# A change to a kernel

A Trainium2 kernel in Tile for eight cores. Each change is traced through the code before it is run; then its result is given, and at the end why.

## The reference

~~~python
import numpy as np
import jax
import jax.numpy as jnp
def _softmax(x, axis=-1):
    return jax.nn.softmax(x, axis=axis)
def _gelu(x):
    return jax.nn.gelu(x, approximate=True)
def _silu(x):
    return jax.nn.silu(x)
def _sigmoid(x):
    return jax.nn.sigmoid(x)
def _layernorm(x, axis=-1, eps=1e-05):
    m = jnp.mean(x, axis=axis, keepdims=True)
    v = jnp.var(x, axis=axis, keepdims=True)
    return (x - m) / jnp.sqrt(v + eps)
def _scatter_add(tgt, idx, src, axis=0):
    return tgt.at[idx].add(src)
def _segment_sum(src, seg, n):
    return jax.ops.segment_sum(src, seg, n)
kernel_name = 'mk_sandwich_d1_jaxref_r8_cba5d4'
def setup_float32(seed: int=0):
    np.random.seed(seed)
    _w = jnp.asarray
    def _L0_attn_setup():
        import jax, jax.numpy as jnp
        import numpy as np
        from math import sqrt
        N_HEAD = 16
        def _reference_tuple_inner(x, Wq_w, Wdkv_w, Wuk_w, Wuv_w, Wo_w):
            B, T, C = x.shape
            nh = N_HEAD
            hs = C // nh
            nl = Wdkv_w.shape[0]
            k_eff = (Wq_w.T @ Wuk_w).reshape(nh, hs, nl)
            v_eff = jnp.transpose((Wuv_w.T @ Wo_w.T).reshape(nl, nh, hs), (1, 0, 2))
            c_kv = x @ Wdkv_w.T
            q = (x @ Wq_w.T).reshape(B, T, nh, hs).transpose(0, 2, 1, 3)
            q_lat = jnp.einsum('bhts,hsl->bhtl', q, k_eff)
            attn = jnp.einsum('bhtl,bkl->bhtk', q_lat, c_kv) / sqrt(hs)
            causal = jnp.tril(jnp.ones((T, T), dtype=bool))
            attn = jnp.where(causal[None, None], attn, -jnp.inf)
            attn = jax.nn.softmax(attn, axis=-1)
            y_lat = jnp.einsum('bhtk,bkl->bhtl', attn, c_kv)
            y = jnp.einsum('bhtl,hld->bhtd', y_lat, v_eff)
            y = y.transpose(0, 2, 1, 3).reshape(B, T, C)
            return (y, c_kv)
        key = jax.random.key(0)
        ks = jax.random.split(key, 6)
        B, T, C, NL = (2, 256, 256, 64)
        s = 0.02
        return {'x': jax.random.normal(ks[0], (B, T, C), jnp.float32), 'Wq_w': jax.random.normal(ks[1], (C, C), jnp.float32) * s, 'Wdkv_w': jax.random.normal(ks[2], (NL, C), jnp.float32) * s, 'Wuk_w': jax.random.normal(ks[3], (C, NL), jnp.float32) * s, 'Wuv_w': jax.random.normal(ks[4], (C, NL), jnp.float32) * s, 'Wo_w': jax.random.normal(ks[5], (C, C), jnp.float32) * s}
    _L0_attn_in = _L0_attn_setup()
    def _L0_ffn_setup():
        import jax, jax.numpy as jnp
        import numpy as np
        B, S, D, I, E, K = (4, 128, 256, 128, 8, 2)
        key = jax.random.key(0)
        ks = jax.random.split(key, 7)
        def w(k, shape, fan_in):
            return jax.random.normal(k, shape, dtype=jnp.float32) * fan_in ** (-0.5)
        return {'hidden_states': jax.random.normal(ks[0], (B, S, D), dtype=jnp.float32), 'router_w': w(ks[1], (D, E), D), 'gate_up_w': w(ks[2], (E, D, 2 * I), D), 'down_w': w(ks[3], (E, I, D), I), 'shared_gate_w': w(ks[4], (D, I), D), 'shared_up_w': w(ks[5], (D, I), D), 'shared_down_w': w(ks[6], (I, D), I)}
    _L0_ffn_in = _L0_ffn_setup()
    _d = {'L0_attn_x': _L0_attn_in['x'], 'L0_attn_Wq_w': _L0_attn_in['Wq_w'], 'L0_attn_Wdkv_w': _L0_attn_in['Wdkv_w'], 'L0_attn_Wuk_w': _L0_attn_in['Wuk_w'], 'L0_attn_Wuv_w': _L0_attn_in['Wuv_w'], 'L0_attn_Wo_w': _L0_attn_in['Wo_w'], 'L0_ffn_router_w': _L0_ffn_in['router_w'], 'L0_ffn_gate_up_w': _L0_ffn_in['gate_up_w'], 'L0_ffn_down_w': _L0_ffn_in['down_w'], 'L0_ffn_shared_gate_w': _L0_ffn_in['shared_gate_w'], 'L0_ffn_shared_up_w': _L0_ffn_in['shared_up_w'], 'L0_ffn_shared_down_w': _L0_ffn_in['shared_down_w']}
    _x0 = _d['L0_attn_x']
    _d['L0_attn_x'] = jax.random.normal(jax.random.fold_in(jax.random.key(0), 1), (16, 256, 256), dtype=_x0.dtype)
    del _x0
    return _d
def reference_float32(L0_attn_x, L0_attn_Wq_w, L0_attn_Wdkv_w, L0_attn_Wuk_w, L0_attn_Wuv_w, L0_attn_Wo_w, L0_ffn_router_w, L0_ffn_gate_up_w, L0_ffn_down_w, L0_ffn_shared_gate_w, L0_ffn_shared_up_w, L0_ffn_shared_down_w):
    def _L0_attn_ref(x, Wq_w, Wdkv_w, Wuk_w, Wuv_w, Wo_w):
        import jax, jax.numpy as jnp
        import numpy as np
        from math import sqrt
        N_HEAD = 16
        def _reference_tuple_inner(x, Wq_w, Wdkv_w, Wuk_w, Wuv_w, Wo_w):
            B, T, C = x.shape
            nh = N_HEAD
            hs = C // nh
            nl = Wdkv_w.shape[0]
            k_eff = (Wq_w.T @ Wuk_w).reshape(nh, hs, nl)
            v_eff = jnp.transpose((Wuv_w.T @ Wo_w.T).reshape(nl, nh, hs), (1, 0, 2))
            c_kv = x @ Wdkv_w.T
            q = (x @ Wq_w.T).reshape(B, T, nh, hs).transpose(0, 2, 1, 3)
            q_lat = jnp.einsum('bhts,hsl->bhtl', q, k_eff)
            attn = jnp.einsum('bhtl,bkl->bhtk', q_lat, c_kv) / sqrt(hs)
            causal = jnp.tril(jnp.ones((T, T), dtype=bool))
            attn = jnp.where(causal[None, None], attn, -jnp.inf)
            attn = jax.nn.softmax(attn, axis=-1)
            y_lat = jnp.einsum('bhtk,bkl->bhtl', attn, c_kv)
            y = jnp.einsum('bhtl,hld->bhtd', y_lat, v_eff)
            y = y.transpose(0, 2, 1, 3).reshape(B, T, C)
            return (y, c_kv)
        return _reference_tuple_inner(x, Wq_w, Wdkv_w, Wuk_w, Wuv_w, Wo_w)[0]
    def _L0_ffn_ref(hidden_states, router_w, gate_up_w, down_w, shared_gate_w, shared_up_w, shared_down_w):
        import jax, jax.numpy as jnp
        import numpy as np
        B, S, D, I, E, K = (4, 128, 256, 128, 8, 2)
        Bb, Ss, Dd = hidden_states.shape
        x = hidden_states.reshape(-1, Dd)
        T = x.shape[0]
        shared = jax.nn.silu(x @ shared_gate_w) * (x @ shared_up_w) @ shared_down_w
        logits = x @ router_w
        top_val, top_idx = jax.lax.top_k(logits, K)
        probs = jnp.zeros_like(logits).at[jnp.arange(T)[:, None], top_idx].set(jax.nn.sigmoid(top_val))
        xin = probs.T[:, :, None] * x[None]
        gu = jnp.einsum('etd,edf->etf', xin, gate_up_w)
        gate, up = jnp.split(gu, 2, axis=-1)
        h = jax.nn.silu(gate) * up
        expert_out = jnp.einsum('eti,eid->etd', h, down_w)
        combined = shared + expert_out.sum(axis=0)
        return combined.reshape(Bb, Ss, Dd)
    x = L0_attn_x
    x = x + _layernorm(_L0_attn_ref(_layernorm(x, axis=-1), L0_attn_Wq_w, L0_attn_Wdkv_w, L0_attn_Wuk_w, L0_attn_Wuv_w, L0_attn_Wo_w), axis=-1)
    x = x + _layernorm(_L0_ffn_ref(_layernorm(x, axis=-1), L0_ffn_router_w, L0_ffn_gate_up_w, L0_ffn_down_w, L0_ffn_shared_gate_w, L0_ffn_shared_up_w, L0_ffn_shared_down_w), axis=-1)
    return x
_drawn_inputs = setup_float32
def setup_float32(seed=0):
    import zlib
    import numpy as np
    out = dict(_drawn_inputs(seed))
    spreads = {}
    factors = {'L0_attn_Wq_w': 2.977, 'L0_attn_Wuk_w': 2.742}
    for name, (base, spread) in spreads.items():
        noise = np.random.default_rng([zlib.crc32(name.encode()), seed]).standard_normal(out[name].shape)
        drawn = base * np.exp(spread * noise) if base else spread * noise
        out[name] = jnp.asarray(drawn.astype(out[name].dtype))
    for name, factor in factors.items():
        out[name] = (out[name] * factor).astype(out[name].dtype)
    return out
def setup_inputs():
    return {k: jnp.asarray(v).astype(jnp.bfloat16) for k, v in setup_float32(0).items()}
def reference(**inputs):
    out = reference_float32(**{k: v.astype(jnp.float32) for k, v in inputs.items()})
    return jax.tree.map(lambda v: v.astype(jnp.bfloat16), out)
~~~

## The kernel

This version passes the check below.

~~~python
import concourse.bass as bass
import concourse.tile as tile
from concourse import mybir
from contextlib import ExitStack
F32 = mybir.dt.float32
F16 = mybir.dt.float16
BF16 = mybir.dt.bfloat16
ACT = mybir.ActivationFunctionType
ALU = mybir.AluOpType
EPS = 1e-5
def input_shard_spec():
    return {"L0_attn_x": (("core_a", "core_b", "hbm"), None, None)}
def kernel(tc, ins, outs):
    nc = tc.nc
    out = outs[0]
    x_d = ins["L0_attn_x"]
    with ExitStack() as es:
        cst = es.enter_context(tc.tile_pool(name="cst", bufs=1))
        wrk = es.enter_context(tc.tile_pool(name="wrk", bufs=2))
        pss = es.enter_context(tc.tile_pool(name="pss", bufs=4, space=bass.MemoryType.PSUM))
        psc = es.enter_context(tc.tile_pool(name="psc", bufs=2, space=bass.MemoryType.PSUM))
        psy = es.enter_context(tc.tile_pool(name="psy", bufs=2, space=bass.MemoryType.PSUM))
        def bank(pool, name, dt=F32):
            return pool.tile([128, 512 if dt == F32 else 1024], dt, tag="b", name=name)
        x_sb = cst.tile([128, 4, 256], BF16, name="x_sb")
        xv = x_d[:, :, :].rearrange("s (t p) c -> p (s t) c", p=128)
        def wload(name, shape, ap):
            t = cst.tile(shape, BF16, name=name)
            nc.sync.dma_start(out=t[:], in_=ap)
            return t
        rows = lambda w: w[:, :].rearrange("(k p) c -> p k c", p=128)
        nc.sync.dma_start(out=x_sb[:, 0:2, :], in_=xv[:, 0:2, :])
        wuk = wload("wuk", [128, 2, 64], rows(ins["L0_attn_Wuk_w"]))
        wq = wload("wq", [128, 2, 256], rows(ins["L0_attn_Wq_w"]))
        wdkv = wload("wdkv", [64, 256], ins["L0_attn_Wdkv_w"][:, :])
        wo = wload("wo", [128, 2, 256], rows(ins["L0_attn_Wo_w"]))
        wuv = wload("wuv", [128, 2, 64], rows(ins["L0_attn_Wuv_w"]))
        nc.sync.dma_start(out=x_sb[:, 2:4, :], in_=xv[:, 2:4, :])
        wr = wload("wr", [128, 2, 8], rows(ins["L0_ffn_router_w"]))
        wsg = wload("wsg", [128, 2, 128], rows(ins["L0_ffn_shared_gate_w"]))
        wsu = wload("wsu", [128, 2, 128], rows(ins["L0_ffn_shared_up_w"]))
        wsd = wload("wsd", [128, 256], ins["L0_ffn_shared_down_w"][:, :])
        wgu = wload("wgu", [128, 8, 2, 256], ins["L0_ffn_gate_up_w"][:, :, :].rearrange("e (k p) f -> p e k f", p=128))
        wdn = wload("wdn", [128, 8, 256], ins["L0_ffn_down_w"][:, :, :].rearrange("e i d -> i e d"))
        idb = cst.tile([128, 128], BF16, name="idb")
        idh = cst.tile([128, 128], F16, name="idh")
        idf = cst.tile([128, 128], F32, name="idf")
        tri = cst.tile([128, 128], F16, name="tri")
        mhalf = cst.tile([128, 1], F32, name="mhalf")
        st_all = cst.tile([128, 16, 9], F32, name="st_all")
        zw = cst.tile([128, 512], F16, name="zw")
        nc.vector.memset(zw[:], 0.0)
        def ident(t):
            nc.vector.memset(t[:], 0.0)
            nc.gpsimd.affine_select(out=t[:], in_=t[:], compare_op=ALU.not_equal, fill=1.0, base=0, pattern=[[-1, 128]], channel_multiplier=1)
        nc.vector.memset(st_all[:], 0.0)
        nc.vector.memset(st_all[:, :, 8:9], 256.0 * EPS)
        nc.vector.memset(mhalf[:], -0.5)
        ident(idb)
        ident(idh)
        nc.vector.memset(tri[:], 1.0)
        nc.gpsimd.affine_select(out=tri[:], in_=tri[:], compare_op=ALU.is_ge, fill=0.0, base=0, pattern=[[1, 128]], channel_multiplier=-1)
        ident(idf)
        wrf = cst.tile([128, 2, 8], F32, name="wrf")
        ke = cst.tile([64, 2, 256], F16, name="ke")
        nc.vector.memset(ke[:], 0.0)
        v_sb = cst.tile([128, 4, 16, 17], F16, name="v_sb")
        nc.gpsimd.memset(v_sb[:, :, :, 16:17], 1.0)
        wps = bank(pss, "warm")
        for _ in range(6):
            nc.tensor.matmul(wps[:], zw[:, 0:128], zw[:], start=True, stop=True)
        OPS = {}
        def op(name, eng, dur, deps, fn, alloc=None, reads=(), after=()):
            OPS[name] = dict(eng=eng, dur=dur if isinstance(dur, tuple) else (dur,) * len(eng), deps=list(deps), fn=fn, alloc=alloc, reads=list(reads), after=list(after))
        C = {}
        def sb(key, shape, dt, bufs=8):
            tag = "_".join(w for w in key.split(".") if not w.isdigit())
            C[key] = wrk.tile(shape, dt, tag=tag, name=tag, bufs=bufs)
            return C[key]
        def ps(pool, key, dt=F32):
            C[key] = bank(pool, key.replace(".", "_"), dt)
            return C[key]
        def copy(eng, o, i):
            return nc.scalar.copy(o, i) if eng == "A" else E(eng).tensor_copy(o, i)
        def cd(cols, half=False):
            return (0.05 + cols * 0.000833, 0.07 + cols * (0.00052 if half else 0.00104))
        def pe(n, cols):
            return n * max(cols / 1900.0, 0.04) + 0.02
        def E(eng):
            return nc.gpsimd if eng == "G" else nc.vector
        def addm(eng, o, i, m):
            if eng == "A":
                nc.scalar.activation(o, i, ACT.Identity, bias=m)
            else:
                E(eng).tensor_scalar(o, i, m, None, ALU.add)
        def stats(tag, i, src, src_dep, reads=(), r_out=None):
            st = st_all[:, i, :]
            op(tag + ".bn", "D", 0.335, [src_dep], lambda: nc.vector.bn_stats(st[:, 0:6], src()), reads=reads)
            op(tag + ".ag", "D", 0.08, [tag + ".bn"], lambda: nc.vector.bn_aggr(sb(tag + ".mv", [128, 2], F32)[:], st))
            def pw():
                r = sb(tag + ".r", [128, 1], F32)[:] if r_out is None else r_out()
                C[tag + ".rr"] = r
                nc.gpsimd.tensor_tensor(r, C[tag + ".mv"][:, 1:2], mhalf[:], ALU.pow)
            op(tag + ".pw", "G", 0.51, [tag + ".ag"], pw)
        ARR = {"x0": 11.05, "wuk": 11.35, "wq": 11.8, "wdkv": 12.1, "wo": 12.5, "wuv": 12.9, "x1": 13.3, "wr": 13.7, "wsh": 15.0, "wgu": 18.2, "wdn": 20}
        wqT = cst.tile([128, 2, 256], F16, name="wqT")
        woT = cst.tile([128, 2, 256], BF16, name="woT")
        mk = cst.tile([128, 2, 2, 256], F16, name="mk")
        nv = cst.tile([128, 2, 256], F16, name="nv")
        ve = cst.tile([64, 256], F16, name="ve")
        xhT = cst.tile([128, 4, 2, 128], F16, name="xhT")
        qT = cst.tile([128, 4, 2, 128], F16, name="qT")
        kT = cst.tile([128, 4, 4, 128], F16, name="kT")
        xc = cst.tile([128, 4, 256], F32, name="xc")
        def wT(w, t, nm):
            def f():
                p = ps(psc, nm + "T.ps", BF16)
                for k in range(2):
                    for o in range(2):
                        nc.tensor.transpose(p[:, k * 256 + o * 128 : k * 256 + o * 128 + 128], w[:, o, k * 128 : (k + 1) * 128], idb[:])
            op(nm + "T.mm", "P", 0.43, [nm], f, alloc=("psc", nm + "T.ps"))
            op(nm + "T", "AD", cd(512, True), [nm + "T.mm"], lambda eng: copy(eng, t[:], C[nm + "T.ps"][:, 0:512].rearrange("p (k o) -> p k o", k=2)), reads=[nm + "T.ps"])
        def f_ke():
            p = ps(pss, "ke.ps")
            for k in range(2):
                nc.tensor.matmul(p[0:64, 0:256], wuk[:, k, :], wq[:, k, :], start=(k == 0), stop=(k == 1))
        def f_kec(e, eng):
            kv = C["ke.ps"][0:64, 0:256].rearrange("l (h e s) -> l h e s", e=2, s=16)
            copy(eng, ke[:, e, :].rearrange("l (h e s) -> l h e s", e=2, s=16)[:, :, e, :], kv[:, :, e, :])
        op("ke.mm", "P", 0.53, ["wuk", "wq"], f_ke, alloc=("pss", "ke.ps"))
        for e in range(2):
            op("ke%d" % e, "AD", (0.16, 0.2), ["ke.mm"], lambda eng, e=e: f_kec(e, eng), reads=["ke.ps"])
        wT(wq, wqT, "wq")
        def f_mk(k):
            nc.tensor.matmul(ps(pss, "mk%d.ps" % k)[:], wdkv[:, k * 128 : (k + 1) * 128], ke[:].rearrange("l e o -> l (e o)"), start=True, stop=True)
        for k in range(2):
            op("mk%d.mm" % k, "P", 0.24, ["ke0", "ke1", "wdkv"], lambda k=k: f_mk(k), alloc=("pss", "mk%d.ps" % k))
            op("mk%d" % k, "AD", cd(512), ["mk%d.mm" % k], lambda eng, k=k: copy(eng, mk[:, k], C["mk%d.ps" % k][:].rearrange("p (e o) -> p e o", e=2)), reads=["mk%d.ps" % k])
        wT(wo, woT, "wo")
        def f_ve():
            p = ps(psc, "ve.ps")
            for k in range(2):
                nc.tensor.matmul(p[0:64, 0:256], wuv[:, k, :], woT[:, k, :], start=(k == 0), stop=(k == 1))
        op("ve.mm", "P", pe(2, 256), ["woT", "wuv"], f_ve, alloc=("psc", "ve.ps"))
        op("ve", "AD", cd(256), ["ve.mm"], lambda eng: copy(eng, ve[:], C["ve.ps"][0:64, 0:256]), reads=["ve.ps"])
        def f_nv():
            p = ps(psc, "nv.ps")
            for k in range(2):
                nc.tensor.matmul(p[:, k * 256 : (k + 1) * 256], wdkv[:, k * 128 : (k + 1) * 128], ve[:], start=True, stop=True)
        op("nv.mm", "P", pe(2, 256), ["ve"], f_nv, alloc=("psc", "nv.ps"))
        op("nv", "AD", cd(512), ["nv.mm"], lambda eng: copy(eng, nv[:], C["nv.ps"][:].rearrange("p (k o) -> p k o", k=2)), reads=["nv.ps"])
        def proj(tt):
            T = "%d" % tt
            stats("l1." + T, tt, lambda: x_sb[:, tt, :], "x%d" % (tt // 2))
            mv = lambda: C["l1." + T + ".mv"]
            op("xh." + T, "DG", (0.256, 1.2), ["l1." + T + ".pw"], lambda eng: E(eng).tensor_scalar(sb("xh." + T, [128, 256], F16)[:], x_sb[:, tt, :], mv()[:, 0:1], C["l1." + T + ".rr"], ALU.subtract, ALU.mult))
            op("xc." + T, "GD", (0.9, 0.28), ["l1." + T + ".ag"], lambda eng: E(eng).tensor_scalar(xc[:, tt, :], x_sb[:, tt, :], mv()[:, 0:1], None, ALU.subtract))
            def f_t():
                p = ps(psc, "xhT.ps." + T, F16)
                for k in range(2):
                    nc.tensor.transpose(p[:, k * 128 : k * 128 + 128], C["xh." + T][:, k * 128 : (k + 1) * 128], idh[:])
            op("xhT.mm." + T, "P", pe(2, 128), ["xh." + T], f_t, alloc=("psc", "xhT.ps." + T))
            op("xhT." + T, "AD", cd(256, True), ["xhT.mm." + T], lambda eng: copy(eng, xhT[:, tt], C["xhT.ps." + T][:, 0:256].rearrange("p (k t) -> p k t", k=2)), reads=["xhT.ps." + T])
            def f_k():
                p = ps(psy, "k.ps." + T)
                for eg in range(4):
                    e, g = eg // 2, eg % 2
                    for k in range(2):
                        nc.tensor.matmul(p[:, eg * 128 : (eg + 1) * 128], mk[:, k, e, g * 128 : (g + 1) * 128], xhT[:, tt, k, :], start=(k == 0), stop=(k == 1))
            def f_q():
                p = ps(psy, "qv.ps." + T)
                for g in range(2):
                    for k in range(2):
                        nc.tensor.matmul(p[:, g * 128 : (g + 1) * 128], wqT[:, k, g * 128 : (g + 1) * 128], xhT[:, tt, k, :], start=(k == 0), stop=(k == 1))
            def f_v():
                for k in range(2):
                    nc.tensor.matmul(C["qv.ps." + T][:, 256:512], xhT[:, tt, k, :], nv[:, k, :], start=(k == 0), stop=(k == 1))
            op("k.mm." + T, "P", pe(8, 128), ["xhT." + T, "mk0", "mk1"], f_k, alloc=("psy", "k.ps." + T))
            op("k." + T, "AD", cd(512), ["k.mm." + T], lambda eng: copy(eng, kT[:, tt], C["k.ps." + T][:].rearrange("p (e t) -> p e t", e=4)), reads=["k.ps." + T])
            op("q.mm." + T, "P", pe(4, 128), ["xhT." + T, "wqT"], f_q, alloc=("psy", "qv.ps." + T))
            op("q." + T, "AD", cd(256), ["q.mm." + T], lambda eng: copy(eng, qT[:, tt], C["qv.ps." + T][:, 0:256].rearrange("p (g t) -> p g t", g=2)), reads=["qv.ps." + T])
            op("v.mm." + T, "P", pe(2, 256), ["xhT." + T, "nv"], f_v, after=["q.mm." + T])
            op("v." + T, "AD", cd(256), ["v.mm." + T], lambda eng: copy(eng, v_sb[:, tt, :, 0:16], C["qv.ps." + T][:, 256:512].rearrange("p (h d) -> p h d", d=16)), reads=["qv.ps." + T])
        for tt in range(4):
            proj(tt)
        op("wrf", "GD", (0.15, 0.08), ["wr"], lambda eng: E(eng).tensor_copy(wrf[:], wr[:]))
        last = {}
        def attn(tt):
            s, t = tt // 2, tt % 2
            def f_s(kb, jp):
                if jp == 0:
                    C["p.%d.%d" % (tt, kb)] = wrk.tile([128, 4, 4, 128], F16, tag="p", name="p", bufs=8)
                b = [ps(pss, "s.ps.%d.%d.%d" % (tt, kb, jp * 2 + jj)) for jj in range(2)]
                for ge in range(4):
                    g, e = ge // 2, ge % 2
                    for jj in range(2):
                        j = jp * 2 + jj
                        r = slice(32 * j, 32 * j + 32)
                        nc.tensor.matmul(
                            b[jj][:, ge * 128 : ge * 128 + 128], kT[r, 2 * s + kb, e * 2 + g, :], qT[r, tt, g, :],
                            start=True, stop=True, tile_position=(32 * j, 0), skip_group_check=True,
                        )
            def f_e(kb, j):
                p = C["p.%d.%d" % (tt, kb)][:, j, :, :]
                last["exp"] = nc.scalar.activation(p, C["s.ps.%d.%d.%d" % (tt, kb, j)][:].rearrange("p (h q) -> p h q", q=128), ACT.Exp, scale=0.25)
            def f_m(kb, j, eng):
                p = C["p.%d.%d" % (tt, kb)][:, j, :, :]
                if eng == "D":
                    nc.vector.tensor_tensor(p, p, tri[:].unsqueeze(1).broadcast_to([128, 4, 128]), ALU.mult)
                else:
                    nc.gpsimd.affine_select(out=p, in_=p, compare_op=ALU.is_ge, fill=0.0, base=0, pattern=[[0, 4], [1, 128]], channel_multiplier=-1)
            def f_av(kb, j):
                if kb == 0 and j == 0:
                    ps(psy, "y.ps.%d" % tt)
                yp = C["y.ps.%d" % tt]
                for ge in range(4):
                    h = (ge // 2) * 8 + j * 2 + ge % 2
                    nc.tensor.matmul(yp[:, h * 17 : h * 17 + 17], C["p.%d.%d" % (tt, kb)][:, j, ge, :], v_sb[:, 2 * s + kb, h, :], start=(kb == 0 and j == 0 and ge == 0), stop=(kb == t), skip_group_check=True)
            for kb in range(t + 1):
                for jp in range(2):
                    N = "%d.%d.%d" % (tt, kb, jp)
                    op("s." + N, "P", 0.37, ["k.%d" % (2 * s + kb), "q.%d" % tt], lambda kb=kb, jp=jp: f_s(kb, jp), alloc=("pss", ["s.ps.%d.%d.%d" % (tt, kb, jp * 2 + jj) for jj in range(2)]), after=[last["s"]] if "s" in last else [])
                    last["s"] = "s." + N
                    for jj in range(2):
                        j = jp * 2 + jj
                        M = "%d.%d.%d" % (tt, kb, j)
                        op("e." + M, "A", 0.48, ["s." + N], lambda kb=kb, j=j: f_e(kb, j), reads=["s.ps." + M])
                        last["e"] = "e." + M
                        pd = "e." + M
                        if kb == t:
                            op("m." + M, "DG", (0.34, 0.58), [pd], lambda eng, kb=kb, j=j: f_m(kb, j, eng))
                            pd = "m." + M
                        op("av." + M, "P", 0.095, [pd, "v.%d" % (2 * s + kb)], lambda kb=kb, j=j: f_av(kb, j), alloc=("psy", "y.ps.%d" % tt) if kb == 0 and j == 0 else None, after=["av.%d.0.0" % tt] if (kb, j) != (0, 0) else [])
        for tt in range(4):
            attn(tt)
        rcs = cst.tile([128, 4, 16], F32, name="rcs")
        def chain(tt):
            T = "%d" % tt
            t = tt % 2
            pv = lambda: C["y.ps." + T][:, 0:272].rearrange("p (h d) -> p h d", d=17)
            avs = ["av.%d.%d.%d" % (tt, kb, j) for kb in range(t + 1) for j in range(4)]
            op("rc." + T, "D", 0.17, avs, lambda: nc.vector.reciprocal(rcs[:, tt, :].unsqueeze(2), pv()[:, :, 16:17]), reads=["y.ps." + T])
            op("y." + T, "D", 0.34, ["rc." + T], lambda: nc.vector.tensor_tensor(sb("y." + T, [128, 256], F32)[:].rearrange("p (h d) -> p h d", d=16), pv()[:, :, 0:16], rcs[:, tt, :].unsqueeze(2).broadcast_to([128, 16, 16]), ALU.mult), reads=["y.ps." + T])
            stats("l2." + T, 4 + tt, lambda: C["y." + T][:], "y." + T)
            op("yc." + T, "DG", (0.263, 0.9), ["l2." + T + ".ag"], lambda eng: E(eng).tensor_scalar(C["y." + T][:], C["y." + T][:], C["l2." + T + ".mv"][:, 0:1], None, ALU.subtract))
            op("wc." + T, "D", 0.4, ["yc." + T, "l2." + T + ".pw", "xc." + T], lambda: nc.vector.scalar_tensor_tensor(sb("wc." + T, [128, 256], F32)[:], C["y." + T][:], C["l2." + T + ".rr"], xc[:, tt, :], ALU.mult, ALU.add))
            def f_t():
                p = ps(psc, "wcT.ps." + T)
                for k in range(2):
                    nc.tensor.transpose(p[:, k * 128 : k * 128 + 128], C["wc." + T][:, k * 128 : (k + 1) * 128], idf[:])
            op("wcT." + T, "P", 0.3, ["wc." + T], f_t, alloc=("psc", "wcT.ps." + T))
            def r_out():
                return sb("pr." + T, [128, 9], F32)[:, 8:9]
            stats("l3." + T, 8 + tt, lambda: C["wc." + T][:], "wc." + T, r_out=r_out)
            op("r3h." + T, "G", 0.175, ["l3." + T + ".pw"], lambda: nc.gpsimd.tensor_scalar(sb("r3h." + T, [128, 1], F32)[:], C["pr." + T][:, 8:9], 0.5, None, ALU.mult))
            op("wf." + T, "AD", cd(256), ["wcT." + T], lambda eng: copy(eng, sb("wf." + T, [128, 256], F32)[:], C["wcT.ps." + T][:, 0:256]), reads=["wcT.ps." + T])
            op("hi." + T, "GAD", (0.45, 0.31, 0.21), ["wf." + T], lambda eng: copy(eng, sb("hi." + T, [128, 256], F16)[:], C["wf." + T][:]))
            def f_lg():
                lg = ps(psc, "lg.ps." + T)
                for k in range(2):
                    nc.tensor.matmul(lg[:, 0:8], C["wf." + T][:, k * 128 : k * 128 + 128], wrf[:, k, :], start=(k == 0), stop=(k == 1))
            op("lg." + T, "P", 0.38, ["wf." + T, "wrf"], f_lg, alloc=("psc", "lg.ps." + T))
            lg = lambda: C["lg.ps." + T][:, 0:8]
            op("th." + T, "A", 0.15, ["lg." + T, "r3h." + T], lambda: nc.scalar.activation(sb("th." + T, [128, 8], F32)[:], lg(), ACT.Tanh, scale=C["r3h." + T][:]), reads=["lg.ps." + T])
            op("mx." + T, "D", 0.07, ["lg." + T], lambda: nc.vector.max(sb("mx." + T, [128, 8], F32)[:], lg()), reads=["lg.ps." + T])
            op("tg." + T, "D", 0.19, ["th." + T], lambda: nc.vector.tensor_scalar(C["th." + T][:], C["th." + T][:], C["r3h." + T][:], C["r3h." + T][:], ALU.mult, ALU.add))
            op("pr." + T, "D", 0.14, ["tg." + T, "mx." + T], lambda: nc.vector.scalar_tensor_tensor(C["pr." + T][:, 0:8], lg(), C["mx." + T][:, 1:2], C["th." + T][:], ALU.is_ge, ALU.mult), reads=["lg.ps." + T])
            def f_dg(e0, n):
                if e0 == 8:
                    C["dg." + T] = wrk.tile([128, 9, 128], F16, tag="dg", name="dg", bufs=4)
                nc.gpsimd.affine_select(out=C["dg." + T][:, e0 : e0 + n, :], in_=C["pr." + T][:, e0 : e0 + n].unsqueeze(2).broadcast_to([128, n, 128]), compare_op=ALU.is_equal, fill=0.0, base=0, pattern=[[0, n], [-1, 128]], channel_multiplier=1)
            op("dg8." + T, "G", 0.25, ["l3." + T + ".pw"], lambda: f_dg(8, 1))
            op("dg0." + T, "G", 0.55, ["pr." + T, "dg8." + T], lambda: f_dg(0, 4))
            op("dg4." + T, "G", 0.55, ["pr." + T, "dg8." + T], lambda: f_dg(4, 4))
            op("x2." + T, "GAD", (0.9, 0.4, 0.28), ["wc." + T], lambda eng: addm(eng, sb("x2." + T, [128, 256], F32)[:], C["wc." + T][:], C["l1." + T + ".mv"][:, 0:1]))
        for tt in range(4):
            chain(tt)
        groups = ((8,), (0, 1), (2, 3), (4, 5), (6, 7))
        def moe(tt, gi):
            grp = groups[gi]
            n = len(grp)
            T = "%d" % tt
            G = "%d.%d" % (tt, gi)
            def f_gu():
                hi = C["hi." + T]
                p = ps(pss, "gu.ps." + G)
                if gi == 0:
                    for half in range(2):
                        for k in range(2):
                            nc.tensor.matmul(p[:, half * 128 : half * 128 + 128], hi[:, k * 128 : k * 128 + 128], (wsg, wsu)[half][:, k, :], start=(k == 0), stop=(k == 1))
                else:
                    for k in range(2):
                        nc.tensor.matmul(p[:], hi[:, k * 128 : k * 128 + 128], wgu[:, grp[0] : grp[0] + 2, k, :], start=(k == 0), stop=(k == 1))
            op("gu." + G, "P", pe(2, 512) if n == 2 else pe(4, 128), ["hi." + T, "wgu"], f_gu, alloc=("pss", "gu.ps." + G), after=["gu.%d.%d" % (tt, gi - 1) if gi else "gu.%d.4" % (tt - 1) if tt else last["s"]])
            def f_sl(i):
                if i == 0:
                    C["sl." + G] = wrk.tile([128, 2, 128], F16, tag="sl", name="sl", bufs=8)
                e = grp[i]
                a = nc.scalar.activation(C["sl." + G][:, i, :], C["gu.ps." + G][:, i * 256 : i * 256 + 128], ACT.Silu, scale=C["pr." + T][:, e : e + 1])
                if "fallback" not in last:
                    tc.add_manual_dep(a.ins, last["exp"].ins.name, mybir.DependencyInfo(mybir.DependencyClass.NoSync, mybir.DependencyReason.DATA), reason="table")
            pd = "l3." + T + ".pw" if gi == 0 else "pr." + T
            for i in range(n):
                op("sl%d." % i + G, "A", 0.25, ["gu." + G, pd], lambda i=i: f_sl(i), reads=["gu.ps." + G], after=[last["e"]] + (["sl0." + G] if i else []))
            def f_h():
                gv = C["gu.ps." + G][:, 0 : n * 256].rearrange("p (i h t) -> p i h t", h=2, t=128)
                nc.vector.tensor_tensor(sb("h." + G, [128, 2, 128], F16)[:, 0:n, :], gv[:, :, 1, :], C["sl." + G][:, 0:n, :], ALU.mult)
            op("h." + G, "D", 0.07 + n * 0.135, ["sl%d." % i + G for i in range(n)], f_h, reads=["gu.ps." + G])
            def f_hT():
                p = ps(psc, "hT.ps." + G)
                for i, e in enumerate(grp):
                    nc.tensor.matmul(p[:, i * 128 : i * 128 + 128], C["h." + G][:, i, :], C["dg." + T][:, e, :], start=True, stop=True)
            op("hT.mm." + G, "P", pe(n, 128), ["h." + G, ["dg8.", "dg0.", "dg0.", "dg4.", "dg4."][gi] + T], f_hT, alloc=("psc", "hT.ps." + G))
            def f_hc(eng):
                copy(eng, sb("hT." + G, [128, 2, 128], F16)[:, 0:n, :], C["hT.ps." + G][:, 0 : n * 128].rearrange("p (i t) -> p i t", t=128))
            op("hT." + G, "AD", cd(n * 128), ["hT.mm." + G], f_hc, reads=["hT.ps." + G])
            def f_dn():
                if gi == 0:
                    ps(psy, "o.ps." + T)
                for i, e in enumerate(grp):
                    nc.tensor.matmul(C["o.ps." + T][:, 0:256], C["hT." + G][:, i, :], wsd[:] if e == 8 else wdn[:, e, :], start=(gi == 0), stop=(e == 7))
            op("dn." + G, "P", pe(n, 256), ["hT." + G, "wdn"], f_dn, alloc=("psy", "o.ps." + T) if gi == 0 else None, after=["dn.%d.%d" % (tt, gi - 1)] if gi else [])
        for tt in range(4):
            for gi in range(5):
                moe(tt, gi)
        every = cst.tile([128, 4, 8, 256], BF16, name="every")
        okc = cst.tile([128, 1], F16, name="okc")
        okt = cst.tile([128, 64], F16, name="okt")
        okall = cst.tile([128, 8, 1], F16, name="okall")
        ones = cst.tile([128, 1], F16, name="ones")
        bad = cst.tile([1, 1], mybir.dt.int32, name="bad")
        nc.vector.memset(ones[:], 1.0)
        ov = out[:, :, :].rearrange("(r s) (t p) c -> s t p r c", s=2, p=128)
        H = {}
        def fin(tt):
            T = "%d" % tt
            o = lambda: C["o.ps." + T][:, 0:256]
            stats("l4." + T, 12 + tt, o, "dn.%d.4" % tt, reads=["o.ps." + T])
            mv, r = (lambda: C["l4." + T + ".mv"]), (lambda: C["l4." + T + ".rr"])
            if tt == 3:
                op("oc." + T, "D", 0.39, ["l4." + T + ".ag"], lambda: nc.vector.tensor_scalar(sb("oc." + T, [128, 256], F32)[:], o(), mv()[:, 0:1], None, ALU.subtract), reads=["o.ps." + T])
                op("ob." + T, "D", 0.39, ["oc." + T, "l4." + T + ".pw", "x2." + T], lambda: nc.vector.scalar_tensor_tensor(sb("ob." + T, [128, 256], BF16)[:], C["oc." + T][:], r(), C["x2." + T][:], ALU.mult, ALU.add))
            else:
                op("nm." + T, "G", 0.2, ["l4." + T + ".pw"], lambda: nc.gpsimd.tensor_scalar(sb("nm." + T, [128, 1], F32)[:], mv()[:, 0:1], r(), -1.0, ALU.mult, ALU.mult))
                op("oc." + T, "A", 0.45, ["nm." + T], lambda: nc.scalar.activation(sb("oc." + T, [128, 256], F32)[:], o(), ACT.Identity, bias=C["nm." + T][:], scale=r()), reads=["o.ps." + T])
                op("ob." + T, "DG", (0.34, 0.6), ["oc." + T, "x2." + T], lambda eng: E(eng).tensor_tensor(sb("ob." + T, [128, 256], BF16)[:], C["oc." + T][:], C["x2." + T][:], ALU.add))
            def f_send():
                cc = H["cc"]
                inc = cc.remote_dma_broadcast_einops(every[:, tt], C["ob." + T][:], remote_sem=cc.sems[tt], repeat="R p f -> S p R f")
                cc.wait_inc(cc.sems[tt], inc, acquire=[every[:, tt]])
                nc.sync.dma_start(out=ov[tt // 2, tt % 2], in_=every[:, tt])
            op("send." + T, "G", 0.1, ["ob." + T], f_send)
        for tt in range(4):
            fin(tt)
        def f_gc():
            nc.gpsimd.tensor_scalar(sb("gd", [128, 64], F32)[:], rcs[:].rearrange("p t h -> p (t h)"), 3.3e-5, 4.0, ALU.max, ALU.min)
        def f_gs():
            cc = H["cc"]
            inc = cc.remote_dma_broadcast_einops(okall[:], okc[:], remote_sem=cc.sems[4], repeat="R p f -> S p R f")
            cc.wait_inc(cc.sems[4], inc, acquire=[okall[:]])
        def f_gr():
            with nc.allow_low_precision("counts up to 64 are exact in fp16"):
                nc.vector.tensor_reduce(out=okc[:], in_=okt[:], axis=mybir.AxisListType.X, op=ALU.add)
        def f_gm():
            nc.tensor.matmul(ps(psc, "gd.ps")[0:1, 0:8], ones[:], okall[:].rearrange("p r f -> p (r f)"), start=True, stop=True)
        def f_gb():
            t = sb("gtot", [1, 1], F32)
            nc.vector.tensor_reduce(out=t[:], in_=C["gd.ps"][0:1, 0:8], axis=mybir.AxisListType.X, op=ALU.add)
            nc.vector.tensor_scalar(bad[:], t[:], -1.0, 65536.0, ALU.mult, ALU.add)
        op("gc", "G", 0.3, ["rc.%d" % tt for tt in range(4)], f_gc)
        op("gd", "D", 0.12, ["gc"], lambda: nc.vector.tensor_tensor(okt[:], C["gd"][:], rcs[:].rearrange("p t h -> p (t h)"), ALU.is_equal))
        op("gr", "D", 0.15, ["gd"], f_gr)
        op("gsend", "G", 0.1, ["gr"], f_gs)
        op("garr", "X", 4.0, ["gsend"], None)
        op("gmm", "P", 0.12, ["garr"], f_gm, alloc=("psc", "gd.ps"))
        op("gbad", "D", 0.35, ["gmm"], f_gb, reads=["gd.ps"])
        ORDER = """
            l1.0.bn:D l1.0.ag:D xc.0:D l1.0.pw:G ke.mm:P l1.1.bn:D l1.1.ag:D wqT.mm:P xc.1:D l1.1.pw:G ke0:A xh.0:D ke1:A woT.mm:P wqT:D xh.1:G mk1.mm:P l1.2.bn:D
            woT:A mk0.mm:P mk1:D xhT.mm.0:P mk0:A ve.mm:P xhT.0:D wrf:G l1.2.ag:D l1.3.bn:D ve:A q.mm.0:P l1.2.pw:G l1.3.ag:D nv.mm:P xc.3:D q.0:A l1.3.pw:G
            k.mm.0:P xh.2:D nv:A xc.2:G xhT.mm.1:P xh.3:D k.0:A v.mm.0:P xhT.1:D xhT.mm.3:P xhT.mm.2:P v.0:A s.0.0.0:P xhT.3:D xhT.2:D k.mm.1:P e.0.0.0:A q.mm.1:P
            k.1:A v.mm.1:P m.0.0.0:D s.0.0.1:P q.1:D e.0.0.1:A q.mm.3:P v.1:D e.0.0.2:A v.mm.3:P m.0.0.1:D s.1.0.0:P e.0.0.3:A v.3:D m.0.0.2:G k.mm.2:P q.3:D
            e.1.0.1:A m.0.0.3:D s.1.0.1:P e.1.0.0:A k.2:D av.0.0.0:P av.0.0.3:P av.0.0.1:P e.1.0.3:A av.0.0.2:P s.1.1.0:P rc.0:D e.1.0.2:A k.mm.3:P y.0:D
            e.1.1.1:A l2.0.bn:D s.1.1.1:P k.3:D e.1.1.0:A q.mm.2:P m.1.1.1:G v.mm.2:P l2.0.ag:D e.1.1.3:A q.2:D av.1.0.0:P av.1.0.3:P l2.0.pw:G av.1.0.1:P yc.0:D
            av.1.1.1:P v.2:A s.2.0.0:P e.1.1.2:A m.1.1.3:G av.1.0.2:P wc.0:D e.2.0.1:A m.1.1.0:G m.1.1.2:D s.2.0.1:P e.2.0.0:A x2.0:D wcT.0:P m.2.0.1:D av.1.1.0:P
            e.2.0.2:A av.1.1.2:P av.1.1.3:P m.2.0.0:G wf.0:D s.3.0.0:P e.2.0.3:A rc.1:D lg.0:P y.1:D hi.0:G e.3.0.1:A s.3.0.1:P l2.1.bn:D m.2.0.3:G e.3.0.0:A
            mx.0:D av.2.0.0:P l2.1.ag:D av.2.0.1:P yc.1:D l2.1.pw:G e.3.0.2:A l3.0.bn:D av.2.0.3:P av.3.0.0:P av.3.0.1:P s.3.1.0:P m.2.0.2:G l3.0.ag:D e.3.0.3:A
            wc.1:D av.3.0.2:P e.3.1.0:A l3.0.pw:G x2.1:D wcT.1:P l3.1.bn:D e.3.1.1:A av.3.0.3:P dg8.0:G av.2.0.2:P s.3.1.1:P l3.1.ag:D r3h.0:G rc.2:D wf.1:A
            gu.0.0:P m.3.1.1:G y.2:D th.0:A e.3.1.2:A gu.0.1:P tg.0:D l3.1.pw:G pr.0:D e.3.1.3:A av.3.1.1:P l2.2.bn:D gu.0.2:P m.3.1.2:D dg8.1:G sl0.0.0:A dg4.0:G
            sl0.0.1:A gu.0.3:P m.3.1.3:D sl1.0.1:A h.0.0:D sl0.0.2:A dg0.0:G lg.1:P h.0.1:D sl1.0.2:A hT.mm.0.0:P sl0.0.3:A hi.1:D gu.0.4:P r3h.1:G m.3.1.0:G
            h.0.2:D sl1.0.3:A hT.0.0:A mx.1:D gu.1.0:P th.1:A h.0.3:D sl0.0.4:A gu.1.1:P tg.1:D sl0.1.0:A pr.1:D sl1.0.4:A l2.2.ag:D gu.1.2:P yc.2:D sl0.1.1:A
            l2.2.pw:G h.0.4:D sl1.1.1:A hT.mm.0.1:P h.1.0:D hT.mm.0.3:P dg4.1:G sl0.1.2:A gu.1.3:P wc.2:D hT.0.1:A hT.0.3:A dg0.1:G l3.2.bn:D hT.mm.0.4:P
            sl1.1.2:A av.3.1.0:P hT.mm.0.2:P h.1.1:D hT.0.4:A dn.0.0:P dn.0.1:P hT.0.2:A h.1.2:D hT.mm.1.0:P sl0.1.3:A gu.1.4:P l3.2.ag:D sl1.1.3:A hT.1.0:D
            l3.2.pw:G x2.2:A hT.mm.1.2:P h.1.3:D wcT.2:P sl0.1.4:A dg8.2:G hT.1.2:D av.3.1.2:P sl1.1.4:A r3h.2:G av.3.1.3:P dn.0.2:P wf.2:A rc.3:D hT.mm.1.3:P
            y.3:D dn.0.3:P hi.2:A gc:G dn.0.4:P hT.1.3:A l2.3.bn:D hT.mm.1.1:P gu.2.0:P l2.3.ag:D gd:D hT.1.1:A h.1.4:D dn.1.0:P l2.3.pw:G lg.2:P sl0.2.0:A
            l4.0.bn:D yc.3:G hT.mm.1.4:P l4.0.ag:D dn.1.1:P th.2:A mx.2:D gr:D hT.1.4:A dn.1.2:P tg.2:D dn.1.3:P pr.2:D gsend:G h.2.0:D l4.0.pw:G dn.1.4:P wc.3:D
            garr:X hT.mm.2.0:P gu.2.1:P l4.1.bn:D nm.0:G x2.3:A dg4.2:G hT.2.0:D gu.2.2:P l3.3.bn:D sl0.2.1:A dg0.2:G sl1.2.1:A l3.3.ag:D wcT.3:P l4.1.ag:D
            sl0.2.2:A gu.2.3:P h.2.1:D l3.3.pw:G sl1.2.2:A wf.3:D oc.0:A hT.mm.2.1:P r3h.3:G h.2.2:D gu.2.4:P sl0.2.3:A hi.3:G hT.2.1:D sl1.2.3:A lg.3:P ob.0:G
            sl0.2.4:A h.2.3:D gu.3.0:P sl1.2.4:A mx.3:D gu.3.1:P th.3:A send.0:G l4.1.pw:G sl0.3.0:A h.2.4:D hT.mm.2.3:P h.3.0:D dg8.3:G dn.2.0:P tg.3:D dn.2.1:P
            hT.2.3:A nm.1:G pr.3:D gu.3.2:P oc.1:A dg0.3:G hT.mm.2.2:P sl0.3.1:A hT.mm.2.4:P ob.1:D dg4.3:G sl0.3.2:A gu.3.3:P hT.2.4:A hT.2.2:D send.1:G
            sl1.3.2:A gu.3.4:P sl1.3.1:A h.3.2:D sl0.3.3:A hT.mm.3.0:P gmm:P sl1.3.3:A h.3.1:D dn.2.2:P hT.3.0:A dn.2.3:P sl0.3.4:A h.3.3:D sl1.3.4:A dn.2.4:P
            gbad:D hT.mm.3.2:P dn.3.0:P l4.2.bn:D hT.3.2:A hT.mm.3.1:P l4.2.ag:D h.3.4:D hT.3.1:A hT.mm.3.3:P l4.2.pw:G hT.3.3:A hT.mm.3.4:P dn.3.1:P nm.2:G
            hT.3.4:D dn.3.2:P oc.2:A dn.3.3:P dn.3.4:P ob.2:G l4.3.bn:D l4.3.ag:D send.2:G oc.3:D l4.3.pw:G ob.3:D send.3:G
        """
        with tc.collective(replica_groups=[list(range(8))], shared_outs=[every[:], okall[:]], sems=5) as ccx:
            H["cc"] = ccx
            ET = mybir.EngineType
            with tc.manual_schedule(engines={ET.PE, ET.Activation, ET.DVE, ET.Pool}):
                for w in ORDER.split():
                    name, eng = w.split(":")
                    o = OPS[name]
                    if o["fn"] is not None:
                        o["fn"](eng) if len(o["eng"]) > 1 else o["fn"]()
                bv = nc.values_load(bad[0:1, 0:1], min_val=0, max_val=65536)
        def true_max_attention(tt):
            s, t = tt // 2, tt % 2
            nk = 128 * (t + 1)
            yp = ps(psy, "y.ps.%d" % tt)
            for h in range(16):
                g, j, e = h // 8, h % 8 // 2, h % 2
                r = slice(32 * j, 32 * j + 32)
                sp = bank(pss, "fs_ps")
                for kb in range(t + 1):
                    nc.tensor.matmul(sp[:, kb * 128 : kb * 128 + 128], qT[r, tt, g, :], kT[r, 2 * s + kb, e * 2 + g, :], start=True, stop=True, tile_position=(32 * j, 0), skip_group_check=True)
                sc = wrk.tile([128, 256], F32, tag="fsc", name="fsc", bufs=2)
                nc.vector.tensor_copy(sc[:, 0:nk], sp[:, 0:nk])
                d = sc[:, t * 128 : t * 128 + 128]
                nc.gpsimd.affine_select(out=d, in_=d, compare_op=ALU.is_ge, fill=-1.0e30, base=0, pattern=[[-1, 128]], channel_multiplier=1)
                m = wrk.tile([128, 1], F32, tag="fm", name="fm", bufs=2)
                nc.vector.tensor_reduce(out=m[:], in_=sc[:, 0:nk], axis=mybir.AxisListType.X, op=ALU.max)
                nc.vector.tensor_scalar(m[:], m[:], -0.25, None, ALU.mult)
                pf = wrk.tile([128, 256], F16, tag="fp", name="fp", bufs=2)
                nc.scalar.activation(pf[:, 0:nk], sc[:, 0:nk], ACT.Exp, scale=0.25, bias=m[:])
                tp = bank(psc, "fpT_ps", F16)
                for kb in range(t + 1):
                    nc.tensor.transpose(tp[:, kb * 128 : kb * 128 + 128], pf[:, kb * 128 : kb * 128 + 128], idh[:])
                pT = wrk.tile([128, 256], F16, tag="fpT", name="fpT", bufs=2)
                nc.vector.tensor_copy(pT[:, 0:nk], tp[:, 0:nk])
                for kb in range(t + 1):
                    nc.tensor.matmul(yp[:, h * 17 : h * 17 + 17], pT[:, kb * 128 : kb * 128 + 128], v_sb[:, 2 * s + kb, h, :], start=(h == 0 and kb == 0), stop=(kb == t), skip_group_check=True)
        with tc.If(bv > 0):
            last["fallback"] = True
            with tc.collective(replica_groups=[list(range(8))], shared_outs=[every[:]], sems=4) as ccx:
                H["cc"] = ccx
                for tt in range(4):
                    true_max_attention(tt)
                    stage = "rc y l2.bn l2.ag l2.pw yc wc wcT l3.bn l3.ag l3.pw r3h wf hi lg th mx tg pr dg8 dg0 dg4 x2"
                    todo = [(w.split(".")[0] + ".%d." % tt + w.split(".")[1]) if "." in w else w + ".%d" % tt for w in stage.split()]
                    for gi in range(5):
                        todo += ["gu.%d.%d" % (tt, gi)] + ["sl%d.%d.%d" % (i, tt, gi) for i in range(len(groups[gi]))] + ["%s.%d.%d" % (w, tt, gi) for w in ("h", "hT.mm", "hT", "dn")]
                    todo += [w % tt for w in ("l4.%d.bn", "l4.%d.ag", "l4.%d.pw", "nm.%d", "oc.%d", "ob.%d", "send.%d")]
                    for w in todo:
                        if w in OPS:
                            o = OPS[w]
                            o["fn"](o["eng"][0]) if len(o["eng"]) > 1 else o["fn"]()
~~~

## The check

Each version is built for the chip and then run in the instruction-level simulator with its race detector on. The run must end, and the outputs must be finite and agree with the reference within bounds. A version can fail by a data race, a semaphore race, a deadlock, NaN or inf, wrong values, a read of memory that it has not written, or a refusal by the build. The simulator fills memory that was never written with NaN and refuses most reads of bytes that still belong to an earlier tile. Tile gives a tile its slot at its first write; tiles of one tag take their slots in the order in which the code first writes them, while other ready work may be reordered; a deadlock over slots is found when the kernel is built.

## Change 1, to the kernel above

~~~diff
--- before.py
+++ after.py
@@ -202,7 +202,7 @@
                         )
             def f_e(kb, j):
                 p = C["p.%d.%d" % (tt, kb)][:, j, :, :]
-                last["exp"] = nc.scalar.activation(p, C["s.ps.%d.%d.%d" % (tt, kb, j)][:].rearrange("p (h q) -> p h q", q=128), ACT.Exp, scale=0.25)
+                last["exp"] = nc.scalar.activation(p, C["s.ps.%d.%d.%d" % (tt, kb, j)][:].rearrange("p (h q) -> p h q", q=128), ACT.Exp, scale=0.9)
             def f_m(kb, j, eng):
                 p = C["p.%d.%d" % (tt, kb)][:, j, :, :]
                 if eng == "D":
~~~

### Trace

1. The diff has one hunk. In `f_e`, the immediate `scale` of the `ACT.Exp` activation goes from 0.25 to 0.9. Shapes, PSUM banks, the `p` tag with `bufs=8`, semaphores, engines and `last["exp"]` stay. What changes is the finite content of the `p` tiles, then `y.ps`, `rcs` and everything after them.

2. Is the operand legal and the order intact? The Trainium skill's ScalarE page says ACTIVATE computes func(scale * in + bias) with an immediate scale. The function is still Exp, so no new table set appears. `f_m` and `f_av` read the same bytes after the same instruction. Nothing about races, slots or waits moves.

3. What scale does the reference want? It divides by sqrt(hs) with hs = 256/16 = 16, so 1/4. `qT` comes from `wqT` without scaling, `ke` and `mk` are plain copies, and `kT` is a plain copy. No other 0.25 or its inverse enters the main path, so 0.9 makes the logits 3.6 times too large there.

4. Can the exponent overflow fp16 in `p`? Estimated spreads are: Wq 0.02*2.977 = 0.0595; Wuk 0.0548; k_eff sqrt(256)*0.0595*0.0548 = 0.052; q 16*0.0595 = 0.95; q_lat 4*0.95*0.052 = 0.199; c_kv 16*0.02 = 0.32. The raw score is then about 0.199*0.32*8 = 0.51. A six-sigma score is 3.1, times 0.9 is 2.8, and exp is about 16. That is far below 65504. A row sum over 256 keys is a few hundred. No inf or NaN arises, and `nc.vector.reciprocal` has a positive input.

5. Does the guard notice? `f_gc` clips `rcs` with `3.3e-5, 4.0`, `gd` compares the result with `rcs` through `is_equal`, and `f_gr` counts up to 64 per partition. `f_gs` broadcasts the counts, and `f_gm` and `f_gb` together sum them to 128*64*8 = 65536 when all are in range. `bad = 65536 - total`. A row is flagged only if its sum lies below 0.25 or above about 30303. The upper side is out of reach by step 4.

6. The lower side: the sum of query row 0 is a single term, exp(0.9*s). It falls below 0.25 when 0.9*s < -1.386, so s < -1.54, about three sigma. There are 16 sequences times 16 heads = 256 such rows. A normal tail gives 0.0013 each, about 0.3 expected; the heavier tail of a rank-16 quadratic form raises that to perhaps 0.7. Row 1 has two keys and needs a mean exponential under 0.125, near 4.5 sigma, which is negligible. With the old 0.25 the limit was s < -5.5, never reached. So whether the guard fires depends on the draw, and the estimate lies close to even.

7. If the guard fires, what then? `with tc.If(bv > 0)` runs `true_max_attention`, which uses `scale=0.25` and `-0.25` for the max. It reads `qT`, `kT` and `v_sb`, which are unaffected by the change. The stages from `rc` to `send` are reissued for all four tiles, and `f_send` rewrites all of `out` through `ov`. `nm.3` is not in `OPS` and is skipped by `if w in OPS`; `oc.3` does its own subtraction. All cores receive the same `okall`, so all take the same branch. The result would then be right.

8. If the guard does not fire, how wrong is the output? Logit spread is 0.46 instead of 0.127. Over many keys the mean of v shrinks with the key count, and the extra weighting shifts y by roughly a third of its own size. `l2` normalises y to unit variance before adding it to x, so the error is about 0.3 beside values near 1 to 2, and router choices flip too. That is well over bf16 rounding and any plausible bound.

9. Weighing: no race, deadlock, NaN or refusal follows. The outcome rests on one rare event, a first-row score below -1.54 among 256. The guard was set to catch range trouble in fp16, not a wrong temperature, and most rows stay well inside its window. The forecast leans to finite but wrong values, with a substantial chance that a single flagged row would send every core through the correct fallback.

Verdict before the run: it gives wrong values (chance of passing: 43 in 100).

### Result

The version gave wrong values.

~~~text
AssertionError: relative error 3.233806e-01 > 2e-2
assert 0.3233805651584001 < 0.02
~~~

## Trying a fix

Step 3 found it: logits 3.6 times too large give the relative error 3.233806e-01 against 2e-2. To keep `scale=0.9`, keys need the factor 0.25/0.9; `f_kec` supplies it once, before `mk` and `kT`. `true_max_attention` reads `kT` too, so both its constants follow.

~~~diff
--- before.py
+++ after.py
@@ -127,5 +127,9 @@
         def f_kec(e, eng):
             kv = C["ke.ps"][0:64, 0:256].rearrange("l (h e s) -> l h e s", e=2, s=16)
-            copy(eng, ke[:, e, :].rearrange("l (h e s) -> l h e s", e=2, s=16)[:, :, e, :], kv[:, :, e, :])
+            ko = ke[:, e, :].rearrange("l (h e s) -> l h e s", e=2, s=16)[:, :, e, :]
+            if eng == "A":
+                nc.scalar.activation(ko, kv[:, :, e, :], ACT.Identity, scale=0.25 / 0.9)
+            else:
+                nc.vector.tensor_scalar(ko, kv[:, :, e, :], 0.25 / 0.9, None, ALU.mult)
         op("ke.mm", "P", 0.53, ["wuk", "wq"], f_ke, alloc=("pss", "ke.ps"))
         for e in range(2):
@@ -428,7 +432,7 @@
                 m = wrk.tile([128, 1], F32, tag="fm", name="fm", bufs=2)
                 nc.vector.tensor_reduce(out=m[:], in_=sc[:, 0:nk], axis=mybir.AxisListType.X, op=ALU.max)
-                nc.vector.tensor_scalar(m[:], m[:], -0.25, None, ALU.mult)
+                nc.vector.tensor_scalar(m[:], m[:], -0.9, None, ALU.mult)
                 pf = wrk.tile([128, 256], F16, tag="fp", name="fp", bufs=2)
-                nc.scalar.activation(pf[:, 0:nk], sc[:, 0:nk], ACT.Exp, scale=0.25, bias=m[:])
+                nc.scalar.activation(pf[:, 0:nk], sc[:, 0:nk], ACT.Exp, scale=0.9, bias=m[:])
                 tp = bank(psc, "fpT_ps", F16)
                 for kb in range(t + 1):
~~~

`ke` feeds only `mk`, and `mk` only `kT`, so 0.9 times 0.25/0.9 restores the reference factor 1/4 and the guard's old window. Values path `nv` stays untouched. Scaled `ke` entries near 0.014 remain normal in fp16. The same engine writes the same bytes, with no new tile or wait. What remains is slightly different fp16 rounding, which could flip a near-tied router choice. Chance of passing: 92 in 100.

The patched version passed the check.

The run confirms that the main path agrees with the reference again. The patch cures the fault: the factor 0.25/0.9 is in `ke` before `mk` and `kT`. It gives up the sharper softmax that `scale=0.9` alone would give. Both edits in `true_max_attention` follow the arithmetic, but no run tested them alone, and likely that arm was not taken; the `else` in `f_kec` is unused, as `ORDER` has `ke0:A` and `ke1:A`. The patched version was not run on a chip.

## Why change 1 failed

The rule comes from the reference, which divides scores by `sqrt(hs)`; the Trainium skill's ScalarE page gives func(scale * in + bias). The product of the exponential's scale and every constant factor that the kernel puts into `qT` or `kT` beyond the reference's projections must be 1/4. Before the change the 0.25 in `f_e` supplied all of it. Column 16 of `v_sb` makes the row sum come from the same exponentials, so the result is a normalised softmax at a wrong temperature, which the guard does not test: it trips only where a row sum leaves its window. A chip would compute the same wrong softmax, so it would be harmed too (not run).

The trace in hindsight. The forecast was right, and step 3 decided it. The patched version bears this out: with 0.9 kept in `f_e` and 0.25/0.9 put into `ke`, the product is 1/4 again and the check passes.

Recounted: 128\*64\*8 = 65536; 16\*16 = 256 first rows; ln(0.25)/0.9 = -1.54, about three times 0.51; 256\*0.0013 is about 0.33; 0.51\*0.9 = 0.46 and 0.51\*0.25 = 0.127.

Two figures were guesses: "perhaps 0.7" in step 6, and in step 8 "roughly a third", which is a shift of y and not the error of the output. The result bears on step 6's open doubt: the correct fallback did not rescue the output, so likely no row sum fell below 0.25; `bv` is not printed.

To carry over. When the scale inside a softmax exponential changes, check it against the reference's factor and any scaling of the operands; then see whether the range guard's limits would trip, because a guard on row sums can miss a wrong temperature.
